# A change to a kernel

A Trainium2 kernel in Tile for eight cores. Each change is traced through the code before it is run; then its result is given, and at the end why.

## The reference

~~~python
import numpy as np
import jax
import jax.numpy as jnp
def _softmax(x, axis=-1):
    return jax.nn.softmax(x, axis=axis)
def _gelu(x):
    return jax.nn.gelu(x, approximate=True)
def _silu(x):
    return jax.nn.silu(x)
def _sigmoid(x):
    return jax.nn.sigmoid(x)
def _layernorm(x, axis=-1, eps=1e-05):
    m = jnp.mean(x, axis=axis, keepdims=True)
    v = jnp.var(x, axis=axis, keepdims=True)
    return (x - m) / jnp.sqrt(v + eps)
def _scatter_add(tgt, idx, src, axis=0):
    return tgt.at[idx].add(src)
def _segment_sum(src, seg, n):
    return jax.ops.segment_sum(src, seg, n)
kernel_name = 'mk_seq_postln_d1_jaxref_r8_a663a2'
def setup_float32(seed: int=0):
    np.random.seed(seed)
    _w = jnp.asarray
    def _L0_attn_setup():
        import jax, jax.numpy as jnp
        import numpy as np
        BATCH, SEQ, EMBED = (8, 128, 256)
        HEADS, LATENT = (16, 64)
        HEAD_DIM = EMBED // HEADS
        NOPE = HEAD_DIM // 4
        ROPE_D = HEAD_DIM - NOPE
        THETA = 10000.0
        def _rope_tables(seq_len):
            freqs = 1.0 / THETA ** (jnp.arange(0, ROPE_D, 2, dtype=jnp.float32) / ROPE_D)
            emb = jnp.arange(seq_len, dtype=jnp.float32)[:, None] * freqs[None, :]
            return (jnp.cos(emb), jnp.sin(emb))
        def _apply_rope(x, cos, sin):
            xe, xo = (x[..., ::2], x[..., 1::2])
            return jnp.concatenate([xe * cos - xo * sin, xo * cos + xe * sin], axis=-1)
        key = jax.random.key(0)
        ks = jax.random.split(key, 5)
        x = jax.random.normal(ks[0], (BATCH, SEQ, EMBED), jnp.float32)
        Wq = jax.random.normal(ks[1], (EMBED, EMBED), jnp.float32) * 0.02
        Wkv_down = jax.random.normal(ks[2], (EMBED, LATENT), jnp.float32) * 0.02
        Wk_up = jax.random.normal(ks[3], (LATENT, EMBED), jnp.float32) * 0.02
        Wv_up = jax.random.normal(ks[4], (LATENT, EMBED), jnp.float32) * 0.02
        return {'x': x, 'Wq': Wq, 'Wkv_down': Wkv_down, 'Wk_up': Wk_up, 'Wv_up': Wv_up}
    _L0_attn_in = _L0_attn_setup()
    def _L0_ffn_setup():
        import jax, jax.numpy as jnp
        import numpy as np
        DIM = 256
        INTER = 176
        N_EXPERTS = 16
        TOP_K = 2
        N_SHARED = 2
        SHARED_INTER = N_SHARED * INTER
        def _swiglu(t, wa, wb, wo):
            h = jax.nn.silu(t @ wa.T) * (t @ wb.T)
            return h @ wo.T
        key = jax.random.key(0)
        ks = jax.random.split(key, 9)
        s = 0.02
        return {'x': jax.random.normal(ks[0], (4, 256, DIM), dtype=jnp.float32), 'gate_w': jax.random.normal(ks[1], (N_EXPERTS, DIM), dtype=jnp.float32) * s, 'w1': jax.random.normal(ks[2], (N_EXPERTS, INTER, DIM), dtype=jnp.float32) * s, 'w2': jax.random.normal(ks[3], (N_EXPERTS, DIM, INTER), dtype=jnp.float32) * s, 'w3': jax.random.normal(ks[4], (N_EXPERTS, INTER, DIM), dtype=jnp.float32) * s, 'sw1': jax.random.normal(ks[5], (SHARED_INTER, DIM), dtype=jnp.float32) * s, 'sw2': jax.random.normal(ks[6], (DIM, SHARED_INTER), dtype=jnp.float32) * s, 'sw3': jax.random.normal(ks[7], (SHARED_INTER, DIM), dtype=jnp.float32) * s}
    _L0_ffn_in = _L0_ffn_setup()
    _d = {'L0_attn_x': _L0_attn_in['x'], 'L0_attn_Wq': _L0_attn_in['Wq'], 'L0_attn_Wkv_down': _L0_attn_in['Wkv_down'], 'L0_attn_Wk_up': _L0_attn_in['Wk_up'], 'L0_attn_Wv_up': _L0_attn_in['Wv_up'], 'L0_ffn_gate_w': _L0_ffn_in['gate_w'], 'L0_ffn_w1': _L0_ffn_in['w1'], 'L0_ffn_w2': _L0_ffn_in['w2'], 'L0_ffn_w3': _L0_ffn_in['w3'], 'L0_ffn_sw1': _L0_ffn_in['sw1'], 'L0_ffn_sw2': _L0_ffn_in['sw2'], 'L0_ffn_sw3': _L0_ffn_in['sw3']}
    _x0 = _d['L0_attn_x']
    _d['L0_attn_x'] = jax.random.normal(jax.random.fold_in(jax.random.key(0), 1), (1, 2048, 256), dtype=_x0.dtype)
    del _x0
    return _d
def reference_float32(L0_attn_x, L0_attn_Wq, L0_attn_Wkv_down, L0_attn_Wk_up, L0_attn_Wv_up, L0_ffn_gate_w, L0_ffn_w1, L0_ffn_w2, L0_ffn_w3, L0_ffn_sw1, L0_ffn_sw2, L0_ffn_sw3):
    def _L0_attn_ref(x, Wq, Wkv_down, Wk_up, Wv_up):
        import jax, jax.numpy as jnp
        import numpy as np
        BATCH, SEQ, EMBED = (8, 128, 256)
        HEADS, LATENT = (16, 64)
        HEAD_DIM = EMBED // HEADS
        NOPE = HEAD_DIM // 4
        ROPE_D = HEAD_DIM - NOPE
        THETA = 10000.0
        def _rope_tables(seq_len):
            freqs = 1.0 / THETA ** (jnp.arange(0, ROPE_D, 2, dtype=jnp.float32) / ROPE_D)
            emb = jnp.arange(seq_len, dtype=jnp.float32)[:, None] * freqs[None, :]
            return (jnp.cos(emb), jnp.sin(emb))
        def _apply_rope(x, cos, sin):
            xe, xo = (x[..., ::2], x[..., 1::2])
            return jnp.concatenate([xe * cos - xo * sin, xo * cos + xe * sin], axis=-1)
        B, S, E = x.shape
        q = (x @ Wq).reshape(B, S, HEADS, HEAD_DIM).transpose(0, 2, 1, 3)
        q_nope, q_rope = (q[..., :NOPE], q[..., NOPE:])
        c_kv = x @ Wkv_down
        k = (c_kv @ Wk_up).reshape(B, S, HEADS, HEAD_DIM).transpose(0, 2, 1, 3)
        v = (c_kv @ Wv_up).reshape(B, S, HEADS, HEAD_DIM).transpose(0, 2, 1, 3)
        k_nope, k_rope = (k[..., :NOPE], k[..., NOPE:])
        cos, sin = _rope_tables(S)
        q_rope = _apply_rope(q_rope, cos, sin)
        k_rope = _apply_rope(k_rope, cos, sin)
        qf = jnp.concatenate([q_nope, q_rope], axis=-1)
        kf = jnp.concatenate([k_nope, k_rope], axis=-1)
        scale = jnp.float32(1.0 / np.sqrt(HEAD_DIM))
        scores = jnp.einsum('bhqd,bhkd->bhqk', qf, kf) * scale
        causal = jnp.triu(jnp.ones((S, S), dtype=bool), k=1)
        scores = jnp.where(causal, -jnp.inf, scores)
        weights = jax.nn.softmax(scores, axis=-1)
        out = jnp.einsum('bhqk,bhkd->bhqd', weights, v)
        return out.transpose(0, 2, 1, 3).reshape(B, S, E)
    def _L0_ffn_ref(x, gate_w, w1, w2, w3, sw1, sw2, sw3):
        import jax, jax.numpy as jnp
        import numpy as np
        DIM = 256
        INTER = 176
        N_EXPERTS = 16
        TOP_K = 2
        N_SHARED = 2
        SHARED_INTER = N_SHARED * INTER
        def _swiglu(t, wa, wb, wo):
            h = jax.nn.silu(t @ wa.T) * (t @ wb.T)
            return h @ wo.T
        shape = x.shape
        t = x.reshape(-1, DIM)
        scores = jax.nn.softmax(t @ gate_w.T, axis=-1)
        weights, indices = jax.lax.top_k(scores, TOP_K)
        y = jnp.zeros_like(t)
        for e in range(N_EXPERTS):
            w_e = jnp.sum(jnp.where(indices == e, weights, 0.0), axis=-1)
            y = y + _swiglu(t, w1[e], w3[e], w2[e]) * w_e[:, None]
        z = _swiglu(t, sw1, sw3, sw2)
        return (y + z).reshape(shape)
    x = L0_attn_x
    x = _layernorm(x + _L0_attn_ref(x, L0_attn_Wq, L0_attn_Wkv_down, L0_attn_Wk_up, L0_attn_Wv_up), axis=-1)
    x = _layernorm(x + _L0_ffn_ref(x, L0_ffn_gate_w, L0_ffn_w1, L0_ffn_w2, L0_ffn_w3, L0_ffn_sw1, L0_ffn_sw2, L0_ffn_sw3), axis=-1)
    return x
_drawn_inputs = setup_float32
def setup_float32(seed=0):
    import zlib
    import numpy as np
    out = dict(_drawn_inputs(seed))
    spreads = {}
    factors = {'L0_attn_Wq': 8.0,
     'L0_attn_Wkv_down': 8.0,
     'L0_attn_Wk_up': 8.0,
     'L0_attn_Wv_up': 8.0,
     'L0_ffn_gate_w': 8.0,
     'L0_ffn_w1': 8.0,
     'L0_ffn_w2': 8.0,
     'L0_ffn_w3': 8.0,
     'L0_ffn_sw1': 2.893,
     'L0_ffn_sw2': 2.868,
     'L0_ffn_sw3': 2.863}
    for name, (base, spread) in spreads.items():
        noise = np.random.default_rng([zlib.crc32(name.encode()), seed]).standard_normal(out[name].shape)
        drawn = base * np.exp(spread * noise) if base else spread * noise
        out[name] = jnp.asarray(drawn.astype(out[name].dtype))
    for name, factor in factors.items():
        out[name] = (out[name] * factor).astype(out[name].dtype)
    return out
def setup_inputs():
    return {k: jnp.asarray(v).astype(jnp.bfloat16) for k, v in setup_float32(0).items()}
def reference(**inputs):
    out = reference_float32(**{k: v.astype(jnp.float32) for k, v in inputs.items()})
    return jax.tree.map(lambda v: v.astype(jnp.bfloat16), out)
~~~

## The kernel

This version passes the check below. Parts that the changes do not touch are left out, as marked.

~~~python
import numpy as np
import ml_dtypes
import concourse.bass as bass
import concourse.tile as tile
from concourse import mybir
BF = mybir.dt.bfloat16
F32 = mybir.dt.float32
FR = mybir.dt.float32r
U32 = mybir.dt.uint32
ACT = mybir.ActivationFunctionType
ALU = mybir.AluOpType
ALL = [list(range(8))]
AXES = ("core_a", "core_b", "hbm")
SHIFT = 80.0
def input_shard_spec():
    return {
        "L0_attn_Wq": (None, AXES),
        "L0_attn_Wk_up": (None, AXES),
        "L0_attn_Wv_up": (None, AXES),
        "L0_ffn_w1": (AXES, None, None),
        "L0_ffn_w2": (AXES, None, None),
        "L0_ffn_w3": (AXES, None, None),
        "L0_ffn_sw1": (AXES, None),
        "L0_ffn_sw2": (None, AXES),
        "L0_ffn_sw3": (AXES, None),
    }
def _rope_table():
    freqs = 1.0 / 10000.0 ** (np.arange(0, 12, 2, dtype=np.float32) / 12)
    emb = np.arange(2048, dtype=np.float32)[:, None] * freqs[None, :].astype(np.float32)
    c, s = np.cos(emb), np.sin(emb)
    t = np.zeros((2048, 32), np.float32)
    t[:, :4] = 1.0
    t[:, 4:16:2] = c
    t[:, 5:16:2] = c
    t[:, 18:24] = -s
    t[:, 26:32] = s
    return np.ascontiguousarray(t.reshape(16, 128, 32).transpose(1, 0, 2))
L_MIN = 1e-25
L_MAX = 1e25
def _selectors():
    e = np.zeros((3, 8, 128), np.int64)
    for r in range(8):
        e[0, r], e[1, r] = r, 8 + r
        e[2, r, 0:48], e[2, r, 48:96], e[2, r, 96:128] = r, 8 + r, 16
    e = e.reshape(-1)
    return (e[None, :] == np.arange(17)[:, None]).astype(ml_dtypes.bfloat16)
def kernel(tc, ins, outs):
# ... lines 48 to 53 left out
    g_dram = [nc.dram_tensor(f"g_dram{i}", [16, n], BF) for i, n in enumerate((128, 64))]
# ... lines 55 to 63 left out
    ):
        xT = cp.tile([128, 2, 2048], BF, name="xT")
        wd = cp.tile([128, 2, 64], BF, name="wd")
        nc.sync.dma_start(out=wd[:], in_=ins["L0_attn_Wkv_down"].rearrange("(h p) l -> p h l", p=128))
        wu = cp.tile([64, 64], BF, name="wu")
        nc.scalar.dma_start(out=wu[:, 0:32], in_=ins["L0_attn_Wk_up"][:, :])
        nc.scalar.dma_start(out=wu[:, 32:64], in_=ins["L0_attn_Wv_up"][:, :])
        wall = cp.tile([128, 2, 96], BF, name="wall")
        wlo = cp.tile([128, 2, 64], BF, name="wlo")
        nc.sync.dma_start_transpose(out=xT[:, :, 0:512], in_=xf[0:512, :])
        nc.scalar.dma_start(out=wall[:, :, 0:32], in_=ins["L0_attn_Wq"].rearrange("(h p) c -> p h c", p=128))
        rope = cp.tile([128, 16, 32], F32, name="rope")
# ... lines 76 to 81 left out
        for nm, snm in (("w1", "sw1"), ("w3", "sw3")):
            t = cp.tile([128, 3, 256], BF, name=nm + "n")
            tl = cp.tile([12, 256], BF, name=nm + "l")
# ... lines 85 to 92 left out
        w2n = cp.tile([128, 2, 396], BF, name="w2n")
# ... lines 94 to 98 left out
        gw = cp.tile([16, 256], BF, name="gw")
        nc.sync.dma_start(out=gw[:], in_=ins["L0_ffn_gate_w"][:, :])
        pid = nc.sync.partition_id()
        xo = [cp.tile([n, 256], BF, name=f"xo{i}") for i, n in enumerate((128, 64, 64))]
# ... lines 103 to 105 left out
        sel = cp.tile([17, 3072], BF, name="sel")
        nc.sync.dma_start(out=sel[:], in_=sel_d[:, :])
        idb = cp.tile([128, 128], BF, name="idb")
        idf = cp.tile([128, 128], F32, name="idf")
        nc.gpsimd.memset(idb[:], 1.0)
        nc.gpsimd.affine_select(idb[:], idb[:], pattern=[[-1, 128]], compare_op=ALU.is_equal, fill=0.0, base=0, channel_multiplier=1)
        qk = cp.tile([128, 16, 4, 64], BF, name="qk")
# ... lines 113 to 115 left out
        va = cp.tile([128, 16, 98], FR, name="va")
        vz = cp.tile([128, 49], F32, name="vz")
# ... lines 118 to 122 left out
        iota = cp.tile([128, 16], F32, name="iota")
        nc.gpsimd.iota(iota[:], pattern=[[1, 16]], base=0, channel_multiplier=0, allow_small_or_imprecise_dtypes=True)
        dummy = cp.tile([128, 1], F32, name="dummy")
        mhalf = cp.tile([128, 1], F32, name="mhalf")
        nc.gpsimd.memset(mhalf[:], -0.5)
        gt = cp.tile([17, 64], BF, name="gt")
        gb = [cp.tile([128, 3, 8, n], BF, name=f"gb{i}") for i, n in enumerate((128, 64))]
        for i in range(2):
            nc.gpsimd.memset(gb[i][96:128, 2], 0.5)
        floor = cp.tile([49, 1], F32, name="floor")
        nc.gpsimd.tensor_tensor(floor[:], idf[0:49, 16:17], idf[0:49, 48:49], ALU.add)
        nc.gpsimd.tensor_scalar(floor[:], floor[:], 1e-30, None, ALU.mult)
        okc = cp.tile([128, 3], F32, name="okc")
        nc.gpsimd.memset(okc[:], 0.0)
        ones = cp.tile([128, 16], F32, name="ones")
        nc.gpsimd.memset(ones[:], 1.0)
        wz = cp.tile([128, 512], BF, name="wz")
        nc.vector.memset(wz[:], 0.0)
        def warm(count, cols=512):
            wps = ps_y.tile([128, 512], F32, name="wps", tag="y")
            for _ in range(count):
                nc.tensor.matmul(wps[:, 0:cols], wz[:, 0:128], wz[:, 0:cols], start=True, stop=True)
        def fold_weights():
            warm(5)
            pd = ps_m.tile([64, 256], BF, name="pd", tag="m")
# ... lines 148 to 150 left out
            wdT = cp.tile([64, 256], BF, name="wdT")
            nc.vector.tensor_copy(wdT[:], pd[:])
            pf = ps_m.tile([128, 2, 64], F32, name="pf", tag="m")
# ... lines 154 to 158 left out
        pending = []
        def flush():
            todo = pending[:]
            pending.clear()
            for fn in todo:
                fn()
        qT = cp.tile([128, 2048], BF, name="qT")
        kT = cp.tile([128, 2048], BF, name="kT")
        def qkv(j):
            js = slice(4 * j, 4 * j + 4)
            pq = ps_m.tile([128, 4, 96], F32, name="pq", tag="m")
            for i in range(4):
                for h in range(2):
                    xt = xT[:, h, 512 * j + 128 * i:512 * j + 128 * i + 128]
                    nc.tensor.matmul(pq[:, i, :], xt, wall[:, h, :], start=h == 0, stop=False)
                    nc.tensor.matmul(pq[:, i, 32:96], xt, wlo[:, h, :], start=False, stop=h == 1)
            nc.scalar.copy(va[:, js, :].rearrange("p t (h c) -> p t h c", h=2)[:, :, :, 0:16], pq[:, :, 64:96].rearrange("p t (h c) -> p t h c", h=2))
            pending.append(lambda: rotate(j, pq))
        def rotate(j, pq):
            js = slice(4 * j, 4 * j + 4)
            src = pq[:, :, 0:64].rearrange("p t (h c) -> p t h c", h=4)
            a = wp.tile([128, 4, 4, 16], F32, name="ra")
            b = wp.tile([128, 4, 4, 16], F32, name="rb")
# ... lines 182 to 192 left out
        def qk_turn(j):
            pr = ps_m.tile([128, 2, 512], BF, name="pr", tag="m")
            for s in (1, 0):
                for i in range(4):
                    nc.tensor.transpose(pr[:, s, 128 * i:128 * i + 128], qk[:, 4 * j + i, 2 * s:2 * s + 2].rearrange("p h c -> p (h c)"), idb[:])
            def evac():
                nc.vector.tensor_copy(kT[:, 512 * j:512 * j + 512], pr[:, 1, :])
                (nc.scalar.copy if j == 0 else nc.vector.tensor_copy)(qT[:, 512 * j:512 * j + 512], pr[:, 0, :])
            pending.append(evac)
        o_send = [cp.tile([n, 8, 34], F32, name=f"o_send{i}") for i, n in enumerate((128, 64, 64))]
        o_recv = [cp.tile([n, 8, 34], F32, name=f"o_recv{i}") for i, n in enumerate((128, 64, 64))]
        class Block:
            def __init__(self, j):
                self.j = j
                self.groups = [[(4 * j + 1, 0, 384, 128), (4 * j + 3, 384, 128, 384)], [(4 * j + 2, 0, 256, 256)]]
                self.groups += [[(kb, 0, 512, 0)] for kb in range(4 * j, -1, -1)]
                self.count = [0, 0]
                self.total = 2 * (4 * j + 4)
                self.po = None
            def scores(self, g):
                j = self.j
                width = sum(s[2] for s in g)
                s_ps = [ps_s.tile([128, 512], F32, name="s_ps", tag="s") for _ in range(2)]
# ... lines 216 to 224 left out
                for h in range(2):
                    p_sb = ppool.tile([128, 512], FR, name="p_sb", tag="p")
# ... lines 227 to 232 left out
            def values(self, g, ps):
                if self.po is None:
                    self.po = [ps_o.tile([49, 512], F32, name="po", tag="o") for _ in range(2)]
# ... lines 236 to 246 left out
            def evacuate(self):
                self.oa = wp.tile([49, 512], F32, name="oa")
                parts = [slice(0, 256), slice(256, 512)] if self.j == 3 else [slice(0, 512)]
                for c in parts:
                    nc.scalar.activation(self.oa[:, c], self.po[0][:, c], ACT.Identity, bias=floor[:])
                def join(c):
                    nc.vector.tensor_tensor(self.oa[:, c], self.oa[:, c], self.po[1][:, c], ALU.add)
                for c in parts:
                    pending.append(lambda c=c: join(c))
            def turn(self):
                j = self.j
                n = 128 if j < 2 else 64
                m = 512 // n
                ot = ps_m.tile([n, m, 64], F32, name="ot", tag="m")
                for i in range(m):
                    nc.tensor.transpose(ot[:, i, 0:49], self.oa[:, n * i:n * i + n], idf[0:49, 0:49])
                dst = o_send[max(j - 1, 0)][:, (4 * j if j < 2 else 0):(4 * j + 4 if j < 2 else 8), :].rearrange("p s (h c) -> p s h c", h=2)
                src = ot[:].rearrange("p s (h c) -> p s h c", h=2)[:, :, :, 0:17]
                pending.append(lambda: nc.vector.tensor_copy(dst, src))
        def exchange(i):
            with tc.collective(replica_groups=ALL, shared_outs=[o_recv[i][:]], sems=1) as cc:
                (recv,) = cc.sems
                blocks[i + 1].turn()
                flush()
                inc = cc.remote_dma_broadcast_einops(o_recv[i][:], o_send[i][:], remote_sem=recv, rearrange="R p S f -> S p R f")
                cc.wait_inc(recv, inc, acquire=[o_recv[i][:]])
        s13 = cp.tile([128, 2, 2, 396], BF, name="s13")
        s2 = cp.tile([128, 3, 256], BF, name="s2")
        s2l = cp.tile([12, 256], BF, name="s2l")
        w13 = cp.tile([128, 8, 2, 2, 396], BF, name="w13")
        w2T = cp.tile([128, 8, 3, 256], BF, name="w2T")
        w2L = cp.tile([96, 256], BF, name="w2L")
        gT = cp.tile([128, 2, 16], BF, name="gT")
        w13L = cp.tile([128, 2, 2, 8, 12], BF, name="w13L")
        def turn_w13(k):
            t, tl = nat[("w1", "w3")[k]]
            pw = ps_m.tile([128, 2, 512], BF, name="pw", tag="m")
            for h in range(2):
                for c in range(3):
                    nc.tensor.transpose(pw[:, h, 128 * c:128 * c + 128], t[:, c, 128 * h:128 * h + 128], idb[:])
                nc.tensor.transpose(pw[:, h, 384:396], tl[:, 128 * h:128 * h + 128], idb[0:12, 0:12])
            pending.append(lambda: nc.scalar.copy(s13[:, k], pw[:, :, 0:396]))
        def turn_w2():
            pw = ps_m.tile([128, 4, 256], BF, name="pw2", tag="m")
            for h in range(2):
                for c in range(3):
                    nc.tensor.transpose(pw[:, c, 128 * h:128 * h + 128], w2n[:, h, 128 * c:128 * c + 128], idb[:])
                nc.tensor.transpose(pw[0:12, 3, 128 * h:128 * h + 128], w2n[:, h, 384:396], idb[:])
            pending.append(lambda: nc.vector.tensor_copy(s2[:], pw[:, 0:3, :]))
            pending.append(lambda: nc.vector.tensor_copy(s2l[:], pw[0:12, 3, :]))
        def gather_w2():
            pg = ps_m.tile([128, 2, 16], BF, name="pg", tag="m")
            for h in range(2):
                nc.tensor.transpose(pg[:, h, :], gw[:, 128 * h:128 * h + 128], idb[0:16, 0:16])
            nc.vector.tensor_copy(gT[:], pg[:])
            with tc.collective(replica_groups=ALL, shared_outs=[w2T[:], w2L[:]], sems=1) as cc:
                (recv,) = cc.sems
                inc = cc.remote_dma_broadcast_einops(w2T[:].rearrange("p r c d -> p r (c d)"), s2[:].rearrange("p c d -> p (c d)"), remote_sem=recv, repeat="R p f -> S p R f")
                inc += cc.remote_dma_broadcast_einops(w2L[:], s2l[:], remote_sem=recv, repeat="R p f -> S (R p) f")
                cc.wait_inc(recv, inc, acquire=[w2T[:], w2L[:]])
        def gather_w13():
            with tc.collective(replica_groups=ALL, shared_outs=[w13[:]], sems=1) as cc:
                (recv,) = cc.sems
                inc = cc.remote_dma_broadcast_einops(w13[:].rearrange("p r a h c -> p r (a h c)"), s13[:].rearrange("p a h c -> p (a h c)"), remote_sem=recv, repeat="R p f -> S p R f")
                cc.wait_inc(recv, inc, acquire=[w13[:]])
        def leftover_w13():
            nc.gpsimd.tensor_copy(w13L[:], w13[:, :, :, :, 384:396].rearrange("p r k h c -> p k h r c"))
        def layernorm(dst, src, n, later=False):
            st = wp.tile([128, 6], F32, name="st")
            nc.vector.bn_stats(st[0:n], src)
            mv = wp.tile([128, 2], F32, name="mv")
            nc.vector.bn_aggr(mv[0:n], st[0:n])
            ve = wp.tile([128, 1], F32, name="ve")
            nc.vector.tensor_scalar(ve[0:n], mv[0:n, 1:2], 1e-5, None, ALU.add)
            rs = wp.tile([128, 1], F32, name="rs")
            nc.gpsimd.tensor_tensor(rs[0:n], ve[0:n], mhalf[0:n], ALU.pow)
            fin = lambda: nc.vector.tensor_scalar(dst, src, mv[0:n, 0:1], rs[0:n], ALU.subtract, ALU.mult)
            pending.append(fin) if later else fin()
        def w13c(k, c, h):
            return w13[:, c % 8, k, h, 128 * (c // 8):128 * (c // 8) + 128] if c < 24 else w13L[:, k, h].rearrange("p r c -> p (r c)")
        class Piece:
            def __init__(self, i):
                self.i, self.n = i, (128, 64, 64)[i]
                n = self.n
                self.base = (0, 1024, 1536)[i]
                self.x1 = cp.tile([n, 256], F32, name=f"x1_{i}")
                self.xh = cp.tile([128, 2, n], BF, name=f"xh_{i}")
                self.hT = cp.tile([128, 25, n], BF, name=f"hT_{i}")
                self.fs = cp.tile([n, 256], BF, name=f"fs_{i}")
                self.fr = cp.tile([n, 8, 256], BF, name=f"fr_{i}")
                self.xl = cp.tile([128, 2, n], BF, name=f"xl_{i}")
                self.y = None
            def norm(self):
                n, i = self.n, self.i
                o = o_recv[i][:].rearrange("p r (h c) -> p r h c", h=2)
                xr = wp.tile([n, 256], F32, name=f"xr{i}", bufs=1)
                rl = wp.tile([n, 8, 2, 1], F32, name=f"rl{i}", bufs=1)
                nc.vector.reciprocal(rl[:], o[:, :, :, 16:17])
                nc.vector.tensor_tensor(xr[:].rearrange("p (r h c) -> p r h c", r=8, h=2), o[:, :, :, 0:16], rl[:].broadcast_to([n, 8, 2, 16]), ALU.mult)
                nc.vector.tensor_tensor(xr[:], xr[:], xo[i][:], ALU.add)
                layernorm(self.x1[:], xr[:], n, True)
            def count(self):
                n, i = self.n, self.i
                l = o_recv[i][:].rearrange("p r (h c) -> p (r h) c", h=2)[:, :, 16]
                ge = wp.tile([n, 16], F32, name="ge", bufs=1)
                nc.vector.tensor_scalar(ge[:], l, L_MIN, None, ALU.is_ge)
                nc.vector.scalar_tensor_tensor(ge[:], l, L_MAX, ge[:], ALU.is_le, ALU.mult, accum_out=okc[0:n, i:i + 1])
            def turn(self):
                n = self.n
                px = ps_m.tile([128, 2, 128], F32, name="px", tag="m")
                for h in range(2):
                    nc.tensor.transpose(px[:, h, 0:n], self.x1[:, 128 * h:128 * h + 128], idf[0:n, 0:n])
                def evac():
                    nc.vector.tensor_copy(self.xh[:], px[:, :, 0:n])
                    nc.vector.tensor_tensor(self.xl[:], px[:, :, 0:n], self.xh[:], ALU.subtract)
                pending.append(evac)
            def gate(self):
                n, i = self.n, self.i
                pl = ps_m.tile([n, 16], F32, name="pl", tag="m")
                k = 0
                for t in (self.xh, self.xl):
                    for h in range(2):
                        nc.tensor.matmul(pl[:], t[:, h, :], gT[:, h, :], start=k == 0, stop=k == 3)
                        k += 1
                pending.extend(self.pick(pl))
            def pick(self, pl):
                n, i = self.n, self.i
                m8 = wp.tile([n, 8], F32, name=f"m8{i}", bufs=1)
                self.nm = wp.tile([n, 1], F32, name=f"nm{i}", bufs=1)
                self.eg = wp.tile([n, 16], F32, name=f"eg{i}", bufs=1)
                self.se = wp.tile([n, 1], F32, name=f"se{i}", bufs=1)
                self.mk = wp.tile([n, 16], F32, name=f"mk{i}", bufs=1)
                i8 = wp.tile([n, 8], U32, name=f"i8{i}", bufs=1)
                fi = wp.tile([n, 2], F32, name=f"fi{i}", bufs=1)
                lg = wp.tile([n, 16], F32, name=f"lg{i}", bufs=1)
                self.lg = lg
                mk = self.mk
                return [
                    lambda: nc.vector.tensor_copy(lg[:], pl[:]),
                    lambda: nc.vector.max(m8[:], lg[:]),
                    lambda: nc.vector.tensor_scalar(self.nm[:], m8[:, 0:1], -1.0, None, ALU.mult),
                    lambda: nc.vector.max_index(i8[:], m8[:], lg[:]),
# ... lines 389 to 392 left out
            def gate_exp(self):
                nc.scalar.activation(self.eg[:], self.lg[:], ACT.Exp, bias=self.nm[:], accum_out=self.se[:])
            def gates(self):
                n, i = self.n, self.i
                re = wp.tile([n, 1], F32, name=f"re{i}", bufs=1)
                nc.vector.reciprocal(re[:], self.se[:])
                nc.vector.tensor_scalar(self.mk[:], self.mk[:], re[:], 0.5, ALU.mult, ALU.mult)
                self.g = wp.tile([n, 17], BF, name=f"g{i}", bufs=1)
                nc.vector.memset(self.g[:, 16:17], 0.5)
                nc.vector.tensor_tensor(self.g[:, 0:16].rearrange("p (w r) -> p r w", w=2), self.eg[:].rearrange("p (r w) -> p r w", w=2), self.mk[:].rearrange("p (r w) -> p r w", w=2), ALU.mult)
            def gate_turn(self):
                n, i = self.n, self.i
                pgt = ps_m.tile([17, n], BF, name="pgt", tag="m")
                nc.tensor.transpose(pgt[:], self.g[:], idb[0:n, 0:n])
                pending.append(lambda: nc.vector.tensor_copy(gt[:], pgt[:]) if i == 2 else self.spread(pgt))
            def spread(self, pgt):
                n, i = self.n, self.i
                gs = wp.tile([16, n], BF, name=f"gs{i}", bufs=1)
                nc.vector.tensor_copy(gs[:], pgt[0:16, :])
                nc.sync.dma_start(out=g_dram[i][:, :], in_=gs[:])
                gd = g_dram[i][:, :].rearrange("(w r) t -> w r t", w=2)
                nc.sync.dma_start(out=gb[i][:, 0:2], in_=gd.unsqueeze(0).broadcast_to([128, 2, 8, n]))
                for w in range(2):
                    nc.sync.dma_start(out=gb[i][48 * w:48 * w + 48, 2], in_=gd[w].unsqueeze(0).broadcast_to([48, 8, n]))
            def spread_pe(self, z):
                n = self.n
                pg = ps_s.tile([128, 8, n], F32, name="pgb", tag="s")
                for c in range(8):
                    nc.tensor.matmul(pg[:, c, :], sel[:, 128 * (8 * z + c):128 * (8 * z + c) + 128], gt[:], start=True, stop=True)
                hT = self.hT[:, 8 * z:8 * z + 8, :]
                gs = wp.tile([128, 8, n], BF, name="gsp", bufs=2)
                nc.scalar.copy(gs[:], pg[:])
                pending.append(lambda: nc.vector.tensor_tensor(hT, hT, gs[:], ALU.mult))
            def up(self, cs, tail, u3_m=False, copy=False, tanh=False):
                n, i = self.n, self.i
                per = (512 if tail else 256) // n
                m = 96 if cs[0] == 24 else 128
                nn = len(cs)
                tanh = tanh or not tail
                if tail:
                    u1 = ps_s.tile([128, per, n], F32, name="u1", tag="s")[0:m, 0:nn]
                    u3 = ps_m.tile([128, per, n], F32, name="u3", tag="m") if u3_m else ps_o.tile([128, per, n], F32, name="u3", tag="o")
                    u3 = u3[0:m, 0:nn]
                else:
                    u = ps_m.tile([128, 2, per, n], F32, name="u", tag="m")
                    u1, u3 = u[0:m, 0, 0:nn], u[0:m, 1, 0:nn]
                for k, u in ((0, u1), (1, u3)):
                    for c in cs:
                        for h in range(2):
                            nc.tensor.matmul(u[:, c - cs[0], :], w13c(k, c, h), self.xh[:, h, :], start=h == 0, stop=h == 1)
                hT = self.hT[0:m, cs[0]:cs[0] + nn, :]
                th = wp.tile([128, per, n], BF, name=f"th{tail}{i}", bufs=3 if tail else 2)[0:m, 0:nn]
                nc.scalar.activation(th, u1, ACT.Tanh if tanh else ACT.Silu, scale=0.5 if tanh else 1.0)
                gain = 2.0 if m == 128 and not tanh else 0.5 if m == 96 and tanh else 1.0
                if copy:
                    t3 = wp.tile([128, per, n], BF, name=f"t3{i}", bufs=2)[0:m, 0:nn]
                    nc.scalar.activation(t3, u3, ACT.Copy, scale=gain)
                    u3, gain = t3, 1.0
                def combine():
                    uu = th
                    if tanh:
                        uu = wp.tile([128, per, n], BF, name=f"uu{tail}{i}", bufs=2)[0:m, 0:nn]
                        nc.vector.scalar_tensor_tensor(uu, th, 1.0, u1, ALU.add, ALU.mult)
                    if gain == 1.0:
                        nc.vector.tensor_tensor(hT, uu, u3, ALU.mult)
                    else:
                        nc.vector.scalar_tensor_tensor(hT, u3, gain, uu, ALU.mult, ALU.mult)
                pending.append(combine)
            def weigh(self, z, pool=False):
                sl = slice(8 * z, 8 * z + 8)
                g = gb[self.i][:, z]
                hT = self.hT[:, sl, :]
                (nc.gpsimd if pool else nc.vector).tensor_tensor(hT, hT, g, ALU.mult)
            def down(self, z):
                n, i = self.n, self.i
                if self.y is None:
                    self.left = 29
                    shape = [128, 256] if n == 128 else [128, 2, n]
                    self.y = ps_y.tile(shape, F32, name="y", tag="y")
                def go(a, b, col, width):
                    start, stop = self.left == 29, self.left == 1
                    if n == 128:
                        nc.tensor.matmul(self.y[:, col:col + width], a, b, start=start, stop=stop, skip_group_check=True)
                    else:
                        for h in range(col // 128, (col + width) // 128):
                            nc.tensor.matmul(self.y[:, h, :], b[:, 128 * h - col:128 * h - col + 128], a, start=start and h == 0, stop=stop and h == 1, skip_group_check=True)
                    self.left -= 1
                for c in (range(8 * z, 8 * z + 8) if z < 3 else [24]):
                    hT = self.hT[:, c, :] if c < 24 else self.hT[0:96, c, :]
                    go(hT, w2T[:, c % 8, c // 8, :] if c < 24 else w2L[:], 0, 256)
                    if c == 0:
                        for t in (self.xh, self.xl):
                            for h in range(2):
                                go(t[:, h, :], idb[:], 128 * h, 128)
            def flip(self):
                ys = wp.tile(list(self.y.shape), F32, name=f"ys{self.i}", bufs=1)
                nc.scalar.copy(ys[:], self.y[:])
                self.y = ys
                if self.n == 64:
                    self.y = ps_m.tile([64, 256], F32, name="yt", tag="m")
                    for h in range(2):
                        nc.tensor.transpose(self.y[:, 128 * h:128 * h + 128], ys[:, h, :], idf[:])
            def close(self):
                layernorm(self.fs[:], self.y[:], self.n)
            def publish(self, close=True):
                n, i = self.n, self.i
                with tc.collective(replica_groups=ALL, shared_outs=[self.fr[:]], sems=1) as cc:
                    (recv,) = cc.sems
                    if close:
                        self.close()
                        inc = cc.remote_dma_broadcast_einops(self.fr[:], self.fs[:], remote_sem=recv, repeat="R p f -> S p R f")
                    cc.wait_inc(recv, inc, acquire=[self.fr[:]])
                nc.sync.dma_start(out=out[self.base:self.base + 8 * n, :].rearrange("(r p) d -> p r d", r=8), in_=self.fr[:])
        cnt_s = cp.tile([16, 3], F32, name="cnt_s")
        cnt_r = cp.tile([16, 8, 3], F32, name="cnt_r")
        flag_f = cp.tile([16, 1], F32, name="flag_f")
        flag = cp.tile([16, 1], mybir.dt.int32, name="flag")
        def tally():
            pc = ps_m.tile([16, 3], F32, name="pc", tag="m")
            nc.tensor.matmul(pc[:], ones[:], okc[:], start=True, stop=True)
            pending.append(lambda: nc.vector.tensor_copy(cnt_s[:], pc[:]))
        def share_tally():
            with tc.collective(replica_groups=ALL, shared_outs=[cnt_r[:]], sems=1) as cc:
                (recv,) = cc.sems
                inc = cc.remote_dma_broadcast_einops(cnt_r[:], cnt_s[:], remote_sem=recv, repeat="R p f -> S p R f")
                cc.wait_inc(recv, inc, acquire=[cnt_r[:]])
        def judge():
            nc.vector.tensor_reduce(flag_f[:], cnt_r[:].rearrange("p r f -> p (r f)"), mybir.AxisListType.X, ALU.add)
            nc.vector.tensor_scalar(flag[:], flag_f[:], 32767.5, None, ALU.is_lt)
        def true_max(j):
            for t in range(4 * j, 4 * j + 4):
                for h in range(2):
                    top = wp.tile([128, 4], F32, name="top")
                    keys = 128 * (t + 1)
                    nch = (keys + 511) // 512
                    for z in range(nch):
                        w = min(512, keys - 512 * z)
                        sp = ps_s.tile([128, 512], F32, name="sp", tag="s")
                        nc.tensor.matmul(
                            sp[:, 0:w], qT[64 * h:64 * h + 48, 128 * t:128 * t + 128], kT[64 * h:64 * h + 48, 512 * z:512 * z + w],
                            start=True, stop=True, tile_position=(64 * h, 0),
                        )
                        ss = ppool.tile([128, 512], F32, name="ss", tag="p")
                        nc.vector.tensor_copy(ss[:, 0:w], sp[:, 0:w])
                        if z == nch - 1:
                            seg = ss[:, w - 128:w]
                            nc.gpsimd.affine_select(seg, seg, pattern=[[-1, 128]], compare_op=ALU.is_ge, fill=-3.0e38, base=0, channel_multiplier=1)
                        nc.vector.tensor_reduce(top[:, z:z + 1], ss[:, 0:w], mybir.AxisListType.X, ALU.max)
                    m = wp.tile([128, 1], F32, name="m")
                    nc.vector.tensor_reduce(m[:], top[:, 0:nch], mybir.AxisListType.X, ALU.max)
                    nc.vector.tensor_scalar(m[:], m[:], -1.0, None, ALU.mult)
                    nc.vector.tensor_copy(qk[:, t, h, 48:49], m[:])
                    nc.vector.tensor_tensor(qk[:, t, h, 49:50], m[:], qk[:, t, h, 48:49], ALU.subtract)
        def start_again():
            for j in range(4):
                true_max(j)
                qk_turn(j)
                flush()
            for j in range(4):
                blocks[j] = bl = Block(j)
                for g in bl.groups:
                    bl.values(g, bl.scores(g))
                bl.evacuate()
                flush()
                if j == 0:
                    bl.turn()
                    flush()
                else:
                    exchange(j - 1)
            for p in P:
                p.y = None
                p.norm()
                flush()
                p.turn()
                flush()
                p.gate()
                flush()
                p.gate_exp()
                p.gates()
                p.gate_turn()
                flush()
                per = 512 // p.n
                for c in list(range(0, 24, per)) + [24]:
                    p.up(list(range(c, c + per)) if c < 24 else [24], True)
                    flush()
                for z in range(3):
                    if p.i < 2:
                        p.weigh(z)
                    else:
                        p.spread_pe(z)
                    flush()
                    p.down(z)
                p.down(3)
                p.flip()
                p.publish()
                flush()
        P = [Piece(i) for i in range(3)]
        blocks = [Block(j) for j in range(4)]
        steps = [(bl, g) for bl in blocks for g in bl.groups]
        last = {}
        for n, (bl, g) in enumerate(steps):
            last[bl.j] = n
        first, second = {}, {}
        def a(step, fn, *args):
            first.setdefault(step, []).append((fn, args))
        def b(step, fn, *args):
            second.setdefault(step, []).append((fn, args))
        e1, e2 = last[1] + 1, last[2] + 1
        a(1, qk_turn, 1)
        a(1, qkv, 2)
# ... lines 603 to 605 left out
        a(4, gather_w13)
        a(4, blocks[0].turn)
        a(5, qk_turn, 2)
        a(7, qk_turn, 3)
# ... lines 610 to 613 left out
        a(e1 + 5, P[0].norm)
        a(e1 + 8, P[0].turn)
        a(e1 + 9, P[0].gate)
        a(e2, P[0].up, [0, 1], False)
        b(e2, P[0].up, [2, 3], False)
        a(e2 + 1, exchange, 1)
        a(e2 + 2, P[0].gate_exp)
        a(e2 + 3, P[0].gates)
        a(e2 + 3, leftover_w13)
        a(e2 + 4, P[0].gate_turn)
        a(e2 + 4, P[0].up, [4, 5], False)
        a(e2 + 5, P[1].norm)
        a(e2 + 6, P[0].up, [6, 7], False)
        a(e2 + 8, P[1].turn)
        a(e2 + 9, P[1].gate)
        a(e2 + 10, P[0].weigh, 0)
        a(e2 + 10, P[0].up, [8, 9], False)
        a(e2 + 11, P[1].gate_exp)
        a(e2 + 12, P[1].gates)
        a(e2 + 12, P[0].count)
        a(e2 + 12, P[1].count)
        a(e2 + 12, P[0].up, [10, 11], False)
        a(e2 + 13, P[1].gate_turn)
        a(e2 + 14, P[0].down, 0)
        def do(fn, *a):
            flush()
            fn(*a)
        fold_weights()
# ... lines 642 to 646 left out
        warm(8, 256)
        flush()
        pending.append(rot1)
        LOOK = 3
# ... lines 651 to 653 left out
        for n, (bl, g) in enumerate(steps):
            flush()
            for fn, args in first.get(n, []):
                do(fn, *args)
            while len(ready) + n < len(steps) and len(ready) <= (2 if steps[n + len(ready)][0].j == 1 else LOOK):
                m = n + len(ready)
                ready[m] = steps[m][0].scores(steps[m][1])
            flush()
            for fn, args in second.get(n, []):
                do(fn, *args)
            bl.values(g, ready.pop(n))
            if n == last[bl.j]:
                if bl.j == 3:
                    nc.scalar.activation(dummy[:], mhalf[:], ACT.Silu)
                bl.evacuate()
        flush()
        o, q, p = P
        def take(fn, *a, **k):
            at = len(pending)
            fn(*a, **k)
            new = pending[at:]
            del pending[at:]
            return new
        def run(*lists):
            lists = [list(x) for x in lists]
            while any(lists):
                for x in lists:
                    if x:
                        x.pop(0)()
        def eighth(c):
            return list(range(8 * c, 8 * c + 8))
        o12 = take(o.up, [12, 13, 14, 15], True, u3_m=True)
        exchange(2)
        run(o12)
        o16 = take(o.up, [16, 17, 18, 19], True)
        o20 = take(o.up, [20, 21, 22, 23], True)
        run(o16)
        o.weigh(1)
        q0 = take(q.up, eighth(0), True)
        o24 = take(o.up, [24], True, u3_m=True)
        run(o20)
        o.weigh(2)
        q8 = take(q.up, eighth(1), True, copy=True)
        run(o24, q0)
        o.down(1)
        o.down(2)
        fin = take(p.norm)
        run(q8, fin)
        o.down(3)
        o.flip()
        run(take(p.turn))
        q24 = take(q.up, [24], True, u3_m=True)
        q16 = take(q.up, eighth(2), True, copy=True)
        nc.scalar.activation(dummy[:], mhalf[:], ACT.Exp)
        pk = take(p.gate)
        run(pk, [p.count, lambda: q.weigh(0)] + q16 + [lambda: q.weigh(1), lambda: q.weigh(2)])
        run(q24)
        p.gate_exp()
        p0 = take(p.up, eighth(0), True, tanh=True, copy=True)
        q.down(0)
        q.down(1)
        p8 = take(p.up, eighth(1), True, tanh=True, copy=True)
        q.down(3)
        q.down(2)
        run(take(tally))
        share_tally()
        p.gates()
        run(p0)
        o.publish()
        p24 = take(p.up, [24], True, u3_m=True, tanh=True, copy=True)
        p16 = take(p.up, eighth(2), True, tanh=True, copy=True)
        run(take(p.gate_turn))
        run(p8, p24)
        s0 = take(p.spread_pe, 0)
        s8 = take(p.spread_pe, 1)
        run(p16, s0, s8)
        q.flip()
        q.publish()
        s16 = take(p.spread_pe, 2)
        p.down(3)
        run(s16)
        for z in range(3):
            p.down(z)
        p.flip()
        judge()
        p.publish()
        bad = nc.values_load(flag[0:1, 0:1], skip_runtime_bounds_check_because="only compared with zero")
        with tc.If(bad > 0):
            start_again()
~~~

## The check

Each version is built for the chip and then run in the instruction-level simulator with its race detector on. The run must end, and the outputs must be finite and agree with the reference within bounds. A version can fail by a data race, a semaphore race, a deadlock, NaN or inf, wrong values, a read of memory that it has not written, or a refusal by the build. The simulator fills memory that was never written with NaN and refuses most reads of bytes that still belong to an earlier tile. Tile gives a tile its slot at its first write; tiles of one tag take their slots in the order in which the code first writes them, while other ready work may be reordered; a deadlock over slots is found when the kernel is built.

## Change 1, to the kernel above

~~~diff
--- before.py
+++ after.py
@@ -324,6 +324,23 @@
             pending.append(fin) if later else fin()
         def w13c(k, c, h):
             return w13[:, c % 8, k, h, 128 * (c // 8):128 * (c // 8) + 128] if c < 24 else w13L[:, k, h].rearrange("p r c -> p (r c)")
+        fs0 = cp.tile([128, 256], BF, name="fs0")
+        fr0 = cp.tile([128, 8, 256], BF, name="fr0")
+        fs12 = cp.tile([64, 2, 256], BF, name="fs12")
+        fr12 = cp.tile([64, 8, 2, 256], BF, name="fr12")
+        def publish(early, fs, fr):
+            with tc.collective(replica_groups=ALL, shared_outs=[fr], sems=1) as cc:
+                (recv,) = cc.sems
+                early()
+                inc = cc.remote_dma_broadcast_einops(fr, fs, remote_sem=recv, repeat="R p f -> S p R f")
+                cc.wait_inc(recv, inc, acquire=[fr])
+        def publish_first():
+            publish(P[0].close, fs0[:], fr0[:])
+            nc.sync.dma_start(out=out[0:1024, :].rearrange("(r p) d -> p r d", r=8), in_=fr0[:])
+        def publish_rest(early):
+            publish(early, fs12[:].rearrange("p z d -> p (z d)"), fr12[:].rearrange("p r z d -> p r (z d)"))
+            for z, eng in ((0, nc.sync), (1, nc.scalar)):
+                eng.dma_start(out=out[1024 + 512 * z:1536 + 512 * z, :].rearrange("(r p) d -> p r d", r=8), in_=fr12[:, :, z])
         class Piece:
             def __init__(self, i):
                 self.i, self.n = i, (128, 64, 64)[i]
@@ -332,8 +349,7 @@
                 self.x1 = cp.tile([n, 256], F32, name=f"x1_{i}")
                 self.xh = cp.tile([128, 2, n], BF, name=f"xh_{i}")
                 self.hT = cp.tile([128, 25, n], BF, name=f"hT_{i}")
-                self.fs = cp.tile([n, 256], BF, name=f"fs_{i}")
-                self.fr = cp.tile([n, 8, 256], BF, name=f"fr_{i}")
+                self.fs = fs0[:] if i == 0 else fs12[:, i - 1]
                 self.xl = cp.tile([128, 2, n], BF, name=f"xl_{i}")
                 self.y = None
             def norm(self):
@@ -458,12 +474,11 @@
                     else:
                         nc.vector.scalar_tensor_tensor(hT, u3, gain, uu, ALU.mult, ALU.mult)
                 pending.append(combine)
-            def weigh(self, z, pool=False):
-                sl = slice(8 * z, 8 * z + 8)
-                g = gb[self.i][:, z]
-                hT = self.hT[:, sl, :]
-                (nc.gpsimd if pool else nc.vector).tensor_tensor(hT, hT, g, ALU.mult)
-            def down(self, z):
+            def weigh(self, cs, pool=False):
+                z, lo, hi = cs[0] // 8, cs[0] % 8, cs[-1] % 8 + 1
+                hT = self.hT[:, cs[0]:cs[-1] + 1, :]
+                (nc.gpsimd if pool else nc.vector).tensor_tensor(hT, hT, gb[self.i][:, z, lo:hi], ALU.mult)
+            def down(self, cs):
                 n, i = self.n, self.i
                 if self.y is None:
                     self.left = 29
@@ -477,7 +492,7 @@
                         for h in range(col // 128, (col + width) // 128):
                             nc.tensor.matmul(self.y[:, h, :], b[:, 128 * h - col:128 * h - col + 128], a, start=start and h == 0, stop=stop and h == 1, skip_group_check=True)
                     self.left -= 1
-                for c in (range(8 * z, 8 * z + 8) if z < 3 else [24]):
+                for c in cs:
                     hT = self.hT[:, c, :] if c < 24 else self.hT[0:96, c, :]
                     go(hT, w2T[:, c % 8, c // 8, :] if c < 24 else w2L[:], 0, 256)
                     if c == 0:
@@ -493,16 +508,7 @@
                     for h in range(2):
                         nc.tensor.transpose(self.y[:, 128 * h:128 * h + 128], ys[:, h, :], idf[:])
             def close(self):
-                layernorm(self.fs[:], self.y[:], self.n)
-            def publish(self, close=True):
-                n, i = self.n, self.i
-                with tc.collective(replica_groups=ALL, shared_outs=[self.fr[:]], sems=1) as cc:
-                    (recv,) = cc.sems
-                    if close:
-                        self.close()
-                        inc = cc.remote_dma_broadcast_einops(self.fr[:], self.fs[:], remote_sem=recv, repeat="R p f -> S p R f")
-                    cc.wait_inc(recv, inc, acquire=[self.fr[:]])
-                nc.sync.dma_start(out=out[self.base:self.base + 8 * n, :].rearrange("(r p) d -> p r d", r=8), in_=self.fr[:])
+                layernorm(self.fs, self.y[:], self.n)
         cnt_s = cp.tile([16, 3], F32, name="cnt_s")
         cnt_r = cp.tile([16, 8, 3], F32, name="cnt_r")
         flag_f = cp.tile([16, 1], F32, name="flag_f")
@@ -577,21 +583,27 @@
                     flush()
                 for z in range(3):
                     if p.i < 2:
-                        p.weigh(z)
+                        p.weigh(list(range(8 * z, 8 * z + 8)))
                     else:
                         p.spread_pe(z)
                     flush()
-                    p.down(z)
-                p.down(3)
+                    p.down(list(range(8 * z, 8 * z + 8)))
+                p.down([24])
                 p.flip()
-                p.publish()
-                flush()
+                if p.i == 0:
+                    publish_first()
+                elif p.i == 1:
+                    p.close()
+                else:
+                    publish_rest(p.close)
         P = [Piece(i) for i in range(3)]
         blocks = [Block(j) for j in range(4)]
         steps = [(bl, g) for bl in blocks for g in bl.groups]
         last = {}
         for n, (bl, g) in enumerate(steps):
             last[bl.j] = n
+        def eighth(c):
+            return list(range(8 * c, 8 * c + 8))
         first, second = {}, {}
         def a(step, fn, *args):
             first.setdefault(step, []).append((fn, args))
@@ -626,7 +638,7 @@
         a(e2 + 6, P[0].up, [6, 7], False)
         a(e2 + 8, P[1].turn)
         a(e2 + 9, P[1].gate)
-        a(e2 + 10, P[0].weigh, 0)
+        a(e2 + 10, P[0].weigh, eighth(0))
         a(e2 + 10, P[0].up, [8, 9], False)
         a(e2 + 11, P[1].gate_exp)
         a(e2 + 12, P[1].gates)
@@ -634,7 +646,8 @@
         a(e2 + 12, P[1].count)
         a(e2 + 12, P[0].up, [10, 11], False)
         a(e2 + 13, P[1].gate_turn)
-        a(e2 + 14, P[0].down, 0)
+        a(e2 + 14, P[0].down, eighth(0))
+        a(e2 + 15, P[0].weigh, [8, 9, 10, 11])
         def do(fn, *a):
             flush()
             fn(*a)
@@ -680,63 +693,67 @@
                 for x in lists:
                     if x:
                         x.pop(0)()
-        def eighth(c):
-            return list(range(8 * c, 8 * c + 8))
         o12 = take(o.up, [12, 13, 14, 15], True, u3_m=True)
         exchange(2)
         run(o12)
         o16 = take(o.up, [16, 17, 18, 19], True)
         o20 = take(o.up, [20, 21, 22, 23], True)
         run(o16)
-        o.weigh(1)
-        q0 = take(q.up, eighth(0), True)
+        o.weigh([16, 17, 18, 19], True)
+        o.weigh([12, 13, 14, 15])
+        q0 = take(q.up, eighth(0), True, copy=True)
         o24 = take(o.up, [24], True, u3_m=True)
         run(o20)
-        o.weigh(2)
+        o.weigh([20, 21, 22, 23], True)
         q8 = take(q.up, eighth(1), True, copy=True)
-        run(o24, q0)
-        o.down(1)
-        o.down(2)
+        q16 = take(q.up, eighth(2), True, copy=True)
+        q24 = take(q.up, [24], True, u3_m=True, copy=True)
+        nc.scalar.activation(dummy[:], mhalf[:], ACT.Exp)
         fin = take(p.norm)
-        run(q8, fin)
-        o.down(3)
-        o.flip()
-        run(take(p.turn))
-        q24 = take(q.up, [24], True, u3_m=True)
-        q16 = take(q.up, eighth(2), True, copy=True)
-        nc.scalar.activation(dummy[:], mhalf[:], ACT.Exp)
+        run(q0, o24)
+        run(fin)
+        xh = take(p.turn)
+        run(q8)
+        o.down([8, 9, 10, 11, 12])
+        run(xh)
+        q.weigh(eighth(0), True)
+        q.weigh(eighth(1), True)
         pk = take(p.gate)
-        run(pk, [p.count, lambda: q.weigh(0)] + q16 + [lambda: q.weigh(1), lambda: q.weigh(2)])
-        run(q24)
+        run(q16)
+        q.weigh(eighth(2), True)
+        run(pk, [lambda: None] + q24 + [p.count])
         p.gate_exp()
-        p0 = take(p.up, eighth(0), True, tanh=True, copy=True)
-        q.down(0)
-        q.down(1)
-        p8 = take(p.up, eighth(1), True, tanh=True, copy=True)
-        q.down(3)
-        q.down(2)
-        run(take(tally))
-        share_tally()
+        p0 = take(p.up, eighth(0), True)
+        p8 = take(p.up, eighth(1), True)
         p.gates()
-        run(p0)
-        o.publish()
-        p24 = take(p.up, [24], True, u3_m=True, tanh=True, copy=True)
-        p16 = take(p.up, eighth(2), True, tanh=True, copy=True)
-        run(take(p.gate_turn))
-        run(p8, p24)
+        gt_ = take(p.gate_turn)
+        tl = take(tally)
+        run(gt_, tl)
         s0 = take(p.spread_pe, 0)
         s8 = take(p.spread_pe, 1)
-        run(p16, s0, s8)
+        o.down([13, 14, 15] + eighth(2) + [24])
+        o.flip()
+        run(p0)
+        p16 = take(p.up, eighth(2), True)
+        run(p8, s0, s8)
+        p24 = take(p.up, [24], True, u3_m=True)
+        share_tally()
+        publish_first()
+        s16 = take(p.spread_pe, 2)
+        for z in range(3):
+            q.down(eighth(z))
+        q.down([24])
         q.flip()
-        q.publish()
-        s16 = take(p.spread_pe, 2)
-        p.down(3)
-        run(s16)
+        run(p16, p24, s16)
+        p.down([24])
+        q.close()
+        judge()
         for z in range(3):
-            p.down(z)
-        p.flip()
-        judge()
-        p.publish()
+            p.down(eighth(z))
+        def end():
+            p.flip()
+            p.close()
+        publish_rest(end)
         bad = nc.values_load(flag[0:1, 0:1], skip_runtime_bounds_check_because="only compared with zero")
         with tc.If(bad > 0):
             start_again()
~~~

### Trace

1. Hunks in order.
 - New tiles `fs0`, `fr0`, `fs12` [64,2,256], `fr12` [64,8,2,256], and functions `publish`, `publish_first`, `publish_rest`. These use one collective with one semaphore per call, and DMAs to `out` on sync and scalar.
 - `Piece.fs` becomes an AP into those tiles; `fr_i` is gone.
 - `weigh(cs, pool)` and `down(cs)` take chunk lists instead of an eighth's number.
 - `close` writes `self.fs`; the method `publish` is removed.
 - `start_again` uses the new calls.
 - `eighth` moves up.
 - Schedule: `weigh` and `down` at e2+10 and e2+14 get lists; a new `a(e2 + 15, P[0].weigh, [8, 9, 10, 11])`.
 - The tail is reordered: pool weighs, copies for `q`, Silu for `p`, pieces 1 and 2 published together.

2. Space. Per partition, the old tiles were 3 × 512 bytes of `fs` and 3 × 4096 of `fr`, which is 13824. The new ones are 512 + 4096 + 1024 + 8192 = 13824. No growth; closed.

3. Publishing. For pieces 1 and 2, core r's fs12 row p holds z = 0 and z = 1. The broadcast `repeat="R p f -> S p R f"` puts it at `fr12[p, r, z, :]`. The output rows `out[1024 + 512 * z:1536 + 512 * z]` viewed as (r p), r=8, have p = 64, so `fr12[:, :, z]` lands on base 1024 for piece 1 and 1536 for piece 2. These are the bases in `(0, 1024, 1536)[i]`. Who writes `fs12[:, 0]`? `q.close()`, before `publish_rest(end)`. Who writes `fs12[:, 1]`? `p.close()` inside `end`, which runs as `early()` before the broadcast. Both halves precede the send. Indices hold.

4. `weigh` arithmetic. For `[12,13,14,15]`: z = 1, lo = 4, hi = 15 % 8 + 1 = 8, so `gb[0][:, 1, 4:8]`, shape [128,4,128], against hT 12..15. For `eighth(2)`: z = 2, lo 0, hi 8. For `[8,9,10,11]`: z = 1, 0:4. Both operands are SBUF tiles, so their memory space does not bar GpSimd for the `pool` form; the Trainium skill's GPSIMD page denies it PSUM. Slices correct.

5. Is every chunk of piece 0 weighed exactly once before its `down`? Chunks 0..7: `a(e2 + 10, P[0].weigh, eighth(0))`. Chunks 12..15, 16..19 and 20..23: in the tail. Chunk 24 comes from shared columns and needs no weight. Chunks 8..11: only `a(e2 + 15, P[0].weigh, [8, 9, 10, 11])`. The old `o.weigh(1)`, which covered 8..15, is deleted. So does step e2+15 exist?

6. Counting steps. `self.groups` begins with two groups, then `for kb in range(4 * j, -1, -1)` adds 4j+1. Block 0: 3. Block 1: 7. Block 2: 11. Block 3: 15. Cross-check with `self.total = 2 * (4 * j + 4)`: segments are 3 + 4j + 1 = 4j + 4 per head, agreeing. Total steps 36, indices 0..35. `last[0]` = 2, `last[1]` = 9, `last[2]` = 20, `last[3]` = 35. Hence e1 = 10, e2 = 21, e2 + 14 = 35, the last step, and e2 + 15 = 36.

7. The only printed consumer of `first` is `for fn, args in first.get(n, [])` inside `for n, (bl, g) in enumerate(steps)`. First trip n = 0, a middle trip n = 21 (e2), last n = 35, where `P[0].down, eighth(0)` is called. n = 36 never occurs. After the loop come `flush()` and `o, q, p = P`; nothing drains key 36. A three-line gap stands before the loop, and other `a(...)` lines are left out, but no printed line gives them these chunks. So the weigh of 8..11 is registered and never issued.

8. What does `o.down([8, 9, 10, 11, 12])` then read? `hT` 8..11 was written by `combine` of `P[0].up` at e2+10 ([8, 9]) and e2+12 ([10, 11]); the flushes emit those before. The bytes are written and finite, merely ungated. So it is no read of unwritten memory and no race: `weigh` is absent, not unordered.

9. Size of the error. For chunks 8..11 the up runs with `tail=False`, so tanh is set and `uu = (th + 1) * u1` is twice silu; the gate in `gb` carries 0.5 times the expert weight. Without it these chunks add two times the full swiglu of 128 of the 176 columns of the second expert of cores 0..3, for every token, instead of zero for most tokens. With weights of 0.02 × 8 = 0.16 and normalised rows of 256, u has a spread near 2.6; a sum over 512 columns with factor 2 and w2 spread 0.16 gives an added term of the order of ten or more, against a residual near 1. The layernorm that follows keeps the changed direction. This affects all of out rows 0..1023.

10. Does `start_again` hide it? It runs only when `bad > 0`, that is when the tally falls below 32767.5. It weighs all of 8z..8z+7, but the counts come from `o_recv`, unaffected by the weigh. On inputs whose sums are in range it is not taken.

11. Remaining places: gains. `q0` with `copy=True` and no tanh gives gain 2.0 in the Copy; `q24`, m = 96, gives 1.0. `p0`, now Silu with no tanh, has gain 2.0, and `p24` 1.0, matching gates of 0.5. `left`: 29 = 25 chunks + 4 residual matmuls. For `o`: 8 + 4, then 5, then 3 + 8 + 1 = 12, total 29; stop falls on chunk 24. For `p`: `[24]` first with start, then 28 more. Consistent.

12. Slots. `q0`, `q8`, `q16`, `q24` are taken with `t3` at bufs=2 and `th` at 3. The third `t3` waits for the combine of `q0`, which needs only its own `th`, `t3` and `hT`, not anything of `q16`; the cycle does not close. For `p`, `spread_pe` needs `gt`, written by `run(gt_, tl)` before. Tag y: `o.flip()` copies `y` out before `q.down`, and `q.flip()` before `p.down([24])`. The pool counts are in lines left out, but no circular need appears.

13. Weighing. No earlier stop was found: tiles are written before reads, collectives keep one semaphore each in the same order on all cores, operands are legal. The missing weigh of chunks 8..11 is certain on every schedule and finite. The forecast is a run that ends with outputs far from the reference in the first 1024 rows.

Verdict before the run: it gives wrong values (chance of passing: 3 in 100).

### Result

The version gave wrong values.

~~~text
AssertionError: relative error 8.511872e-01 > 2e-2
assert 0.8511872263995104 < 0.02
~~~

## Trying a fix

Step 7 found it: relative error 8.511872e-01 against 2e-2 is the ungated chunks 8..11 of `P[0]`, because `a(e2 + 15, P[0].weigh, [8, 9, 10, 11])` names key 36 of 36 steps. The weigh must fall between `up` at `e2 + 12` and the tail's `o.down`; every other printed key stays within 35.

~~~diff
--- before.py
+++ after.py
@@ -648,5 +648,5 @@
         a(e2 + 13, P[1].gate_turn)
         a(e2 + 14, P[0].down, eighth(0))
-        a(e2 + 15, P[0].weigh, [8, 9, 10, 11])
+        a(e2 + 14, P[0].weigh, [8, 9, 10, 11])
         def do(fn, *a):
             flush()
~~~

Key 35 is the last step, so the weigh is now issued once. `do` flushes before it, and the combine of `[10, 11]` was flushed earlier, so `hT` holds its product; `gb[0]` comes from `gate_turn` at `e2 + 4`. `o.down([8, 9, 10, 11, 12])` follows in the tail. One Vector multiply needs no new tile or slot. What remains is a second numeric fault in pieces 1 and 2 that the large error hid; the gains and `left` counts speak against it. Chance of passing: 93 in 100.

The patched version passed the check.

The pass confirms that issuing the multiplication of chunks 8 to 11 was the one repair needed within the check's bounds; the patched version was not run on a chip. It is a cure: the missing work is now done, and no part of the change is given up. The pass says nothing certain of the fallback `start_again`, which these inputs need not take.

## Why change 1 failed

An entry in `first` is executed only if its key is an index that the loop over `steps` visits; nothing reports a key that is never looked up. The rule comes from the kernel's own code. Before the change, `o.weigh(1)` stood directly in the tail and depended on no key. A chip would execute the same program without the multiplication and give wrong rows too (not run).

The trace in hindsight. The forecast was right, and by the true cause. Steps 5 to 7 decided it, and the patch, which changes only the key, confirms them.

In step 9 the "order of ten or more" is an estimate that no run measured; the message gives only the relative error. Step 10 takes the fallback as not taken, which fits the result, since its full weighing would have rewritten the rows. Step 12 leaves the pool counts to unprinted lines; the patched version keeps the same tail, so its pass settles that doubt for the build and the simulator. The pass also bears out the gains and the `left` counts of step 11 within the check's bounds.

To carry over. When work is entered in a table by computed step and drained by a loop, compute the largest key and compare it with the last index the loop visits, above all where the change deletes the call that did that work before.
